# A change to a kernel

A Trainium2 kernel in raw Bass. Each change is traced through the code before it is run; then its result is given, and at the end why.

## The inputs

From the reference program:

~~~python
kernel_name = 'mk_adj_resnorm_d1_adj_r2_423bc6'
~~~

The reference program's inputs, by name, type and shape:

~~~text
x: float32 [16, 512, 384]
adj: float32 [16, 512, 512]
L0_gnn_wq: float32 [384, 384]
L0_gnn_bq: float32 [384]
L0_gnn_wk: float32 [384, 384]
L0_gnn_bk: float32 [384]
L0_gnn_wv: float32 [384, 384]
L0_gnn_bv: float32 [384]
L0_gnn_wo: float32 [384, 384]
L0_gnn_bo: float32 [384]
L0_gnn_w1: float32 [384, 1536]
L0_gnn_b1: float32 [1536]
L0_gnn_w2: float32 [1536, 384]
L0_gnn_b2: float32 [384]
L0_gnn_alpha1: float32 [384]
L0_gnn_gamma1: float32 [384]
L0_gnn_alpha2: float32 [384]
L0_gnn_gamma2: float32 [384]
~~~

## The kernel

This version passes the check below. Parts that the changes do not touch are left out, as marked.

~~~python
from contextlib import ExitStack
import concourse.bass as bass
from concourse import mybir
FP32 = mybir.dt.float32
FP32R = mybir.dt.float32r
ALU = mybir.AluOpType
ACT = mybir.ActivationFunctionType
P = 128
B, N, D = 16, 512, 384
H = 8
DH = D // H
F = 1536
TT = N // P
KT = D // P
JT = F // P
LAST = B - 1
EPS_RMS = 1e-6
# ... lines 18 to 25 stand in the diff
        out.append((t, f - t * P, f - h * DH, n))
        f += n
# ... lines 28 to 48 stand in the diff
assert len(SHARED_USES) % 2 == 0
def left_out(step, b):
    if not isinstance(b, int):
# ... lines 52 to 54 left out
    return b == LAST and step in PROLOGUE_USES
def batch_of(step, b):
    if step == "pv7":
# ... lines 58 to 73 stand in the diff
def pair_at(b, p):
    return b + p // PAIRS, p % PAIRS // 2, p % 2
def pairs_of(b, p):
    if isinstance(b, int) and not 0 <= b + p // PAIRS < B:
        return []
    return [pair_at(b, p)]
def wait_past(eng, sem, value):
    if isinstance(value, int) and value <= 0:
        return
    eng.wait_ge(sem, value)
def wait_apart(eng, sem, value, passed):
    if isinstance(value, int):
        wait_past(eng, sem, value)
    else:
        eng.compute_val(value)
        eng.wait_ge(passed, 1)
        eng.wait_ge(sem, value)
class Shared:
    def __init__(self, nc, stack):
        def sb(name, shape, dt=FP32):
            return stack.enter_context(nc.sbuf_tensor(name, shape, dt))
        def sem(name):
            return stack.enter_context(nc.semaphore(name))
        self.nc = nc
        self.wo_hi = sb("wo_hi", [P, KT, D], FP32R)
        self.wo_lo = sb("wo_lo", [P, KT, D], FP32R)
        self.ctx_raw = sb("ctx_raw", [P, CTX_PARTS, N])
# ... lines 101 to 107 stand in the diff
        self.x1 = self.rows[:, :].rearrange("p (t d) -> p t d", t=TT)
        self.w1_hi = self.weights_hi[:, :].rearrange("p (k f) -> p k f", k=KT)
        self.w1_lo = self.weights_lo[:, 0:KT * F].rearrange("p (k f) -> p k f", k=KT)
        self.ident = sb("ident", [P, P])
# ... lines 112 to 121 left out
        self.consts_ready = sem("consts_ready")
        self.consts_loaded = sem("shared_consts_loaded")
# ... lines 124 to 143 left out
    def store_context(self, sp, ctx_dram, b, h):
        sp.wait_ge(self.ctx_staged, H * b + h + 1)
# ... lines 146 to 151 left out
    def invert_sums(self, dve, b, part):
        dve.wait_ge(self.ctx_loaded, DMA * (b + 1))
        wait_past(dve, self.ctx_divided, KT * b)
        cols = slice(part * P, (part + 1) * P)
        self.nc.vector.reciprocal(self.inv_sum[:, cols], self.ctx_raw[:, KT, cols]).then_inc(self.sum_inverted, 1)
# ... lines 157 to 166 left out
    def context_high(self, act, ctx_hi, b, k):
        act.wait_ge(self.ctx_divided, KT * b + k + 1)
        wait_past(act, self.wo_ready, TT * b)
        self.nc.scalar.activation(ctx_hi[:, k, :], self.ctx_raw[:, k, :], ACT.Identity,
                                  bias=self.bv_c[:, k:k + 1]).then_inc(self.ctx_hi_done, 1)
    def context_low(self, dve, ctx_hi, ctx_lo, b, k):
        dve.wait_ge(self.ctx_hi_done, KT * b + k + 1)
        self.nc.vector.scalar_tensor_tensor(out=ctx_lo[:, k, :], in0=self.ctx_raw[:, k, :],
                                            scalar=self.bv_c[:, k:k + 1], in1=ctx_hi[:, k, :].bitcast(FP32),
                                            op0=ALU.add, op1=ALU.subtract).then_inc(self.ctx_split, 1)
# ... lines 177 to 191 left out
    def first_power(self, pool, b, t):
        wait_apart(pool, self.squared1, TT * b + t + 1, self.consts_ready)
        pool.tensor_scalar(self.mean_sq[:, t:t + 1], self.sum_sq[:, t:t + 1], 1.0 / D, EPS_RMS,
                           ALU.mult, ALU.add).then_inc(self.mean1_ready, 1)
        pool.wait_ge(self.mean1_ready, TT * b + t + 1)
        pool.tensor_tensor(self.rms[:, t:t + 1], self.mean_sq[:, t:t + 1], self.minus_half[:, t:t + 1], ALU.pow)\
            .then_inc(self.rms1_ready, 1)
    def first_scale(self, dve, b, t):
        dve.wait_ge(self.rms1_ready, TT * b + t + 1)
        self.nc.vector.scalar_tensor_tensor(out=self.x1[:, t, :], in0=self.x1[:, t, :], scalar=self.rms[:, t:t + 1],
                                            in1=self.alpha1_b[:, :], op0=ALU.mult, op1=ALU.mult)\
            .then_inc(self.scaled1, 1)
    def add_gamma(self, pool, b, t):
        pool.wait_ge(self.scaled1, TT * b + t + 1)
        pool.tensor_tensor(self.x1[:, t, :], self.x1[:, t, :], self.gamma1_b[:, :], ALU.add)\
            .then_inc(self.x1_ready, 1)
    def project_out(self, bank, ctx_hi, ctx_lo, t):
        toks = slice(t * P, (t + 1) * P)
# ... lines 210 to 224 left out
    def x1T_high(self, act, bank, b, k):
        act.wait_ge(self.x1_transposed, KT * b + k + 1)
        self.nc.scalar.activation(self.in_hi[:, k, :], bank[:, :], ACT.Copy).then_inc(self.x1T_hi_done, 1)
# ... lines 228 to 231 left out
def attention_phase(nc, shared, x, xT, adj, wq, bqT, wk, bkT, wv, bvT, wo, bo, w1, b1T, alpha1, gamma1,
                    ctx_dram):
    ctx = ExitStack()
    with ctx:
        def sb(name, shape, dt=FP32):
            return ctx.enter_context(nc.sbuf_tensor(name, shape, dt))
        def pb(name, shape):
            return ctx.enter_context(nc.psum_tensor(name, shape, FP32))
        def sem(name):
            return ctx.enter_context(nc.semaphore(name))
# ... lines 242 to 254 stand in the diff
        probs = sb("probs", [P, 8, N])
        pT_hi = sb("pT_hi", [P, 2, TT, TT, P], FP32R)
        pT_lo = sb("pT_lo", [P, 2, TT, TT, P], FP32R)
        ctx_stage = shared.ctx_stage
        bq_c = sb("bq_c", [P, KT])
# ... lines 260 to 267 stand in the diff
        xT_loaded = sem("xT_loaded")
        adj_loaded = [sem(f"adj_loaded{i}") for i in range(2)]
        adj_first_loaded = [sem(f"adj_first_loaded{i}") for i in range(2)]
        consts_ready = shared.consts_ready
# ... lines 272 to 274 left out
        xT_split = sem("xT_split")
        proj_ready = sem("proj_ready")
# ... lines 277 to 282 stand in the diff
        scores_ready = sem("scores_ready")
        logits_ready = sem("logits_ready")
        exp_done = sem("exp_done")
        transposed = sem("transposed")
        pT_hi_done = sem("pT_hi_done")
        pT_lo_done = sem("pT_lo_done")
# ... lines 289 to 292 left out
        w1_hi_done = sem("w1_hi_done")
        w1_lo_done = sem("w1_lo_done")
        bq_scaled = sem("bq_scaled")
        wo_loaded = sem("wo_loaded")
        wo_hi_done = sem("wo_hi_done")
# ... lines 298 to 320 stand in the diff
        @block.sync
        def _(sp):
# ... lines 323 to 330 left out
            def load_adj_pair(b, pair):
                wait_apart(sp, logits_ready, score_no(b - 1, H - 1, 2 * pair + 1), consts_loaded)
                load_adj(adj_s[:, 2 * pair:2 * pair + 2, :], b, pair, adj_loaded[pair])
            def stack_projection(b, kind, t, earlier):
# ... lines 335 to 352 stand in the diff
            def load_ahead():
                for tile, vector in ((shared.bv_c, bvT), (shared.b1_c, b1T), (shared.bo_b, bo.partition_broadcast(P)),
# ... lines 355 to 373 stand in the diff
                    shared.load_context(sp, ctx_dram, 1)
            def batch(b, last=False):
                for p in range(PAIRS):
                    if p == 0 and not last:
                        sp.wait_ge(xT_split, KT * (b + 1))
                        load_xT(b + 1)
                    if p == 1 and not last:
                        wait_apart(sp, logits_ready, score_no(b, 0, TT - 1), consts_loaded)
# ... lines 382 to 386 left out
                    if p == 3 and isinstance(b, int) and b == LAST - 1:
                        for par in range(2):
# ... lines 389 to 396 stand in the diff
                    for of, h, _ in context_at(b, p):
                        shared.store_context(sp, ctx_dram, of, h)
            wide = probs[:, :, :].rearrange("p a n -> p (a n)")
            for i, (n, w) in enumerate((("q", wq), ("k", wk), ("v", wv))):
                sp.dma_start(wide[:, i * KT * D:(i + 1) * KT * D].rearrange("p (k n) -> p k n", k=KT),
                             w.rearrange("(k p) n -> p k n", p=P)).then_inc(w_loaded[n], DMA)
                if n == "q":
                    load_xT(0)
                    sp.dma_start(bq_c[:, :], bqT).then_inc(consts_loaded, DMA)
                    sp.dma_start(bk_c[:, :], bkT).then_inc(consts_loaded, DMA)
# ... lines 407 to 418 left out
        def _(pool):
            def xT_low(b, k):
# ... lines 421 to 453 stand in the diff
            pool.wait_ge(consts_ready, 3)
            pool.affine_select(out=ident[:, :], in_=ident[:, :], compare_op=ALU.not_equal, fill=1.0,
                               base=0, pattern=[[-1, P]], channel_multiplier=1).then_inc(consts_ready, 1)
            for k in range(KT):
                xT_low(0, k)
            pool.wait_ge(wo_loaded, DMA)
            pool.tensor_copy(shared.wo_hi[:, :, :], wo_raw).then_inc(wo_hi_done, 1)
# ... lines 461 to 470 stand in the diff
        def _(act):
# ... lines 472 to 490 stand in the diff
                wait_past(act, pv_ready, H * b)
                nc.scalar.activation(v_s[:, kt, :, 0:DH],
                                     ps_g[shared_bank(f"v{kt}")][:, 0:D].rearrange("p (h d) -> p h d", h=H),
                                     ACT.Copy)\
                  .then_inc(v_hi_done, 1)
            def exponent(b, h, qt):
                at = ring(h, qt)
# ... lines 498 to 508 stand in the diff
                wait_past(act, ctx_stored[h % 2], DMA * (H // 2 * b + h // 2))
# ... lines 510 to 544 stand in the diff
            act.wait_ge(consts_ready, 4)
            act.wait_ge(bq_scaled, 1)
            def prologue_hi(step):
                project_hi(0, step[0], int(step[1]), shared_bank(step, prologue=True))
            for step in PROLOGUE_USES[:2]:
                prologue_hi(step)
            for kt in range(TT):
# ... lines 552 to 560 stand in the diff
                batch(b)
            batch(LAST, last=True)
            act.wait_ge(shared.wo_ready, TT)
            for k in range(KT):
                shared.x1T_high(act, x1T_banks[k], 0, k)
            stage_context(LAST, H - 1)
# ... lines 567 to 573 stand in the diff
                                               op0=ALU.add, op1=ALU.subtract).then_inc(proj_lo, 1)
            def v_lo(b, kt):
                dve.wait_ge(v_hi_done, TT * b + kt + 1)
# ... lines 577 to 602 stand in the diff
                    if step in WO_STEPS:
                        t = WO_STEPS.index(step)
# ... lines 605 to 636 stand in the diff
                w_raw = wide[:, i * KT * D:(i + 1) * KT * D]
                dve.wait_ge(w_loaded[n], DMA)
                if n == "q":
                    nc.vector.tensor_scalar(w_raw, w_raw, DH ** -0.5, None, ALU.mult).then_inc(w_step, 1)
# ... lines 641 to 647 left out
                if n == "k":
                    dve.wait_ge(consts_loaded, 2 * DMA)
# ... lines 650 to 655 left out
            for step in PROLOGUE_USES[:2]:
                prologue_lo(step)
            for kt in range(TT):
# ... lines 659 to 666 stand in the diff
                batch(b)
            batch(LAST - 1)
# ... lines 669 to 672 left out
        def _(pe):
            def wait_for_bank(step, b):
                user, of = use_before(step, b)
                kind, no = user[:-1], int(user[-1])
                if kind == "v":
                    pe.wait_ge(v_lo_done, TT * of + no + 1)
                elif kind == "pv":
                    pe.wait_ge(ctx_staged, H * of + no + 1)
                elif isinstance(of, int) and of == B:
                    pe.wait_ge(shared.resid1_ready, WO_STEPS.index(user) + 1)
                else:
                    pe.wait_ge(proj_lo, proj_no(of, kind, no))
            def three_passes(out, pairs, done, split=None):
# ... lines 686 to 693 left out
                last.then_inc(done, 1)
            def project(kind, t, bank, first=False):
                cols = slice(t * P, (t + 1) * P)
                three_passes(ps_g[bank][:, :],
                             [((w_hi[kind][:, k, cols], w_lo[kind][:, k, cols]),
                               (xT_hi[:, k, :], xT_lo[:, k, :])) for k in range(KT)], proj_ready,
                             split=xT_split if first else None)
            def project_v(kt):
                toks = slice(kt * P, (kt + 1) * P)
# ... lines 703 to 732 stand in the diff
                    for part, pT in enumerate((pT_hi[:, h % 2], pT_lo[:, h % 2])):
                        last = nc.tensor.matmul(out, lhsT=v_head, rhs=pT[:, :, kt, :],
                                                start=(kt == 0 and part == 0), stop=(kt == TT - 1 and part == 1))
                last.then_inc(pv_ready, 1)
            def project_out_at(p):
                for step in SIDE.get(p, []):
                    if step in WO_STEPS:
                        t = WO_STEPS.index(step)
                        wait_for_bank(step, LAST)
                        if t == 0:
# ... lines 743 to 766 stand in the diff
                step = PROLOGUE_USES[i]
# ... lines 768 to 775 left out
            pe.wait_ge(consts_ready, 4)
            pe.wait_ge(w_ready["v"], 1)
            for kt in range(TT):
                if kt < 2:
                    pe.wait_ge(proj_lo, kt + 1)
                else:
                    pe.wait_ge(v_lo_done, kt - 1)
# ... lines 783 to 791 stand in the diff
                batch(b)
# ... lines 793 to 799 stand in the diff
    with ctx:
        def sb(name, shape, dt=FP32):
            return ctx.enter_context(nc.sbuf_tensor(name, shape, dt))
        def pb(name, shape):
            return ctx.enter_context(nc.psum_tensor(name, shape, FP32))
        def sem(name):
            return ctx.enter_context(nc.semaphore(name))
# ... lines 807 to 837 left out
        consts_loaded = sem("consts2_loaded")
        consts_ready = shared.consts_ready
# ... lines 840 to 864 left out
        CHUNKS = []
# ... lines 866 to 873 left out
        def _(sp):
            def rows(ap):
                return ap.rearrange("(t p) d -> p t d", p=P)
            def load_chunk(i):
                buf, src, _, _ = CHUNKS[i]
                sp.dma_start(buf.rearrange("p (j d) -> p j d", d=D), src).then_inc(chunk_loaded[i], DMA)
# ... lines 880 to 884 left out
            def batch(b, first=False, two_more=True, last=False):
                if two_more and not first:
                    wait_apart(sp, ctx_split, KT * (b + 2), consts_loaded)
                    shared.load_context(sp, ctx_dram, b + 2)
                if not first:
                    for t in (TT - 2, TT - 1):
                        store(b - 1, t)
                    wait_apart(sp, out_stored, DMA * TT * b, consts_loaded)
                    load_z_rows(b)
                if not last:
                    wait_apart(sp, xb2_ready, TT * (b + 1), consts_loaded)
                    wait_apart(sp, x1_transposed, KT * (b + 1), consts_loaded)
                    shared.load_x1_rows(sp, x, b + 1)
                if first:
                    sp.wait_ge(chunk_lo, 2)
                    load_z_rows(b)
                    for par in range(2):
                        sp.wait_ge(shared.ctx_stored[par], DMA * B * H // 2)
# ... lines 903 to 920 left out
        def _(pool):
# ... lines 922 to 972 left out
        def _(act):
# ... lines 974 to 1016 left out
        def _(dve):
            def split_chunk(i):
                buf, _, hi, lo = CHUNKS[i]
# ... lines 1020 to 1094 left out
        def _(pe):
# ... lines 1096 to 1109 left out
            def batch(b, first=False, two_more=True, last=False):
# ... lines 1111 to 1123 left out
                for t in range(TT):
                    wait_past(pe, resid2_ready, TT * b + t + 1 - 2)
                    toks = slice(t * P, (t + 1) * P)
                    n = 0
                    for j in range(JT):
                        if t == 0:
                            pe.wait_ge(h_lo_done, JT * b + j + 1)
                        for lhsT, rhs in ((h_hi[:, j, toks], w2_hi[:, j, :]), (h_hi[:, j, toks], w2_lo[:, j, :]),
                                          (h_lo[:, j, toks], w2_hi[:, j, :])):
                            end = nc.tensor.matmul(ps_y[t % 2][:, 0:D], lhsT=lhsT, rhs=rhs, start=(n == 0),
# ... lines 1134 to 1147 left out
        shared = Shared(nc, stack)
        attention_phase(nc, shared, x, xT, adj, wq, bqT, wk, bkT, wv, bvT, wo, bo, w1, b1T, alpha1, gamma1, ctx_dram)
        feed_forward_phase(nc, shared, x, ctx_dram, w2, b2, alpha2, gamma2, out)
def kernel(x, adj, **layer):
# ... lines 1152 to 1170 left out
    for name, a in ins:
        arrays[f"in_{name}"] = _np.ascontiguousarray(a)
        args.append(nc.dram_tensor(f"in_{name}", a.shape, mybir.dt.from_np(a.dtype), kind="ExternalInput").ap())
    args.append(nc.dram_tensor("out_0", (B, N, D), FP32, kind="ExternalOutput").ap())
# ... lines 1175 to 1177 left out
~~~

## The check

Each version is built for the chip and then run in the instruction-level simulator with its race detector on. The run must end, and the outputs must be finite and agree with the reference within bounds. A version can fail by a data race, a semaphore race, a deadlock, NaN or inf, wrong values, a read of memory that it has not written, or a refusal by the build. The simulator fills memory that was never written with NaN and refuses most reads of bytes that still belong to an earlier tile. The race detector takes semaphore waits and drains, with what follows from them, as order. Queue order serves between TensorE's matmuls and transposes, except in the row-tile case below; on another engine it does not order a compute instruction's write after an earlier compute instruction's read, whatever the distance. It also counts as data races, when nothing orders them, two engines on one PSUM bank and 32-partition quadrant, reads included; two matmuls from different row tiles of one tiling mode into one bank and quadrant; and two Pool instructions in which different Q7 cores both read or both write the same 16 partitions, the cores being counted from each operand's start partition. A wait on an engine's compute instruction covers its earlier compute instructions. Most reads of SBUF or PSUM bytes last written under another tensor's name are refused, padding included.

## Change 1, to the kernel above

~~~diff
--- before.py
+++ after.py
@@ -18,8 +18,8 @@
 EPS_LN = 1e-5
 BIG = 3.0e38
 DMA = 16
-def pieces_of_head(h):
-    out, f, end = [], h * DH, (h + 1) * DH
+def pieces_of_head(h, first=0, past=DH):
+    out, f, end = [], h * DH + first, h * DH + past
     while f < end:
         t = f // P
         n = min(end, (t + 1) * P) - f
@@ -28,21 +28,43 @@
     return out
 def heads_of_tile(t):
     return [h for h in range(H) if any(p[0] == t for p in pieces_of_head(h))]
+WIDE = 2 * DH + 32
+TAIL = 32
+TAIL_ROWS = DH - TAIL
+GROUP = 32
+OWN = 1
+COPIED = (0, 2, 3)
+HIGH, LOW = 0, 1
+STACKS = {"q": [(HIGH, 0, 0, DH), (HIGH, DH, 0, DH), (LOW, 2 * DH, 0, TAIL), (LOW, None, TAIL, DH)],
+          "k": [(HIGH, 0, 0, DH), (LOW, DH, 0, DH), (HIGH, 2 * DH, 0, TAIL)]}
+assert WIDE == P and OWN * GROUP == TAIL
+def stacks_of(kind, t):
+    out = []
+    for h in heads_of_tile(t):
+        for part, row, first, past in STACKS[kind]:
+            for tile, src, dim, n in pieces_of_head(h, first, past):
+                if tile == t:
+                    out.append((h, part, None if row is None else row + dim - first, src, n))
+    return out
+def tail_heads(t):
+    return [h for h in range(H) if pieces_of_head(h, TAIL, DH)[0][0] == t]
 LO = 64
 V_COLS = LO + DH
 ROWS = 16
 assert H * ROWS == P and DH == KT * ROWS and LO == DH + ROWS
 CTX_PARTS = V_COLS // ROWS
-STACK_DMAS = [2 * len(heads_of_tile(t)) for t in range(KT)]
+STACK_DMAS = {kind: [len(stacks_of(kind, t)) for t in range(KT)] for kind in "qk"}
 PAIRS = 2 * H
-AHEAD = 3
-SIDE = {0: ["k2"], 1: ["v0", "v1"], 2: ["v2", "v3"], 6: ["q0"], 8: ["k0"], 10: ["q1"], 12: ["k1"], 14: ["q2"]}
-XT_AT = (2, 3, 4)
+AHEAD = 2
+SIDE = {1: ["v0", "v1"], 2: ["v2", "v3"], 4: ["k2"], 7: ["q0"], 8: ["k0"], 10: ["q1"], 12: ["k1"], 14: ["q2"]}
+XT_AT = {5: (0, 1), 6: (2,)}
 PROLOGUE_USES = ["q0", "k0", "q1", "k1", "q2"]
 VALUES = ["v0", "v1", "v2", "v3"]
-PARTS_HI = {"q": (0, 2), "k": (0,)}
 WO_STEPS = ["q0", "k0", "q1", "k1"]
 W1_PARTS = 2
+W1_ORDER = (0, 3, 1, 2, 4, 5)
+W1_AT = {3: 2, 5: 3, 8: 4, 10: 5}
+SCALE_AT = {11: (0,), 13: (1,), 14: (2, 3)}
 W1_COLS = F // W1_PARTS
 PROJECTIONS = [f"{kind}{t}" for t in range(KT) for kind in "qk"]
 SHARED_USES = [s for p in range(PAIRS) for s in ([f"pv{(p // 2 - 1) % H}"] if p % 2 else []) + SIDE.get(p, [])]
@@ -58,16 +80,15 @@
         return b - 1
     return b + 1 if step in PROLOGUE_USES else b
 def shared_bank(step, prologue=False):
-    return (PROLOGUE_USES if prologue else SHARED_USES).index(step) % 2
+    return PROLOGUE_USES.index(step) % 2 if prologue else (SHARED_USES.index(step) + 1) % 2
 def use_before(step, b):
     at = SHARED_USES.index(step)
     for s in SHARED_USES[at % 2:at:2][::-1]:
         if not left_out(s, b) or b == LAST and s in WO_STEPS:
             return s, batch_of(s, b)
     if isinstance(b, int) and b == 0:
-        return PROLOGUE_USES[at % 2::2][-1], 0
+        return PROLOGUE_USES[shared_bank(step)::2][-1], 0
     s = [s for s in SHARED_USES[at % 2::2] if not left_out(s, b - 1)][-1]
-    assert shared_bank(WO_STEPS[0]) != shared_bank("pv7") == shared_bank("pv6")
     return s, batch_of(s, b - 1)
 def steps_of(p, b, kinds):
     return [(s, s[:-1], int(s[-1])) for s in SIDE.get(p, []) if s[:-1] in kinds and not left_out(s, b)]
@@ -101,7 +122,7 @@
         self.inv_sum = sb("inv_sum", [P, N])
         self.ctx_stage = sb("ctx_stage", [P, 2, N])
         self.weights_hi = sb("weights_hi", [P, KT * F], FP32R)
-        self.weights_lo = sb("weights_lo", [P, 3 * KT * D + 3 * N], FP32R)
+        self.weights_lo = sb("weights_lo", [P, KT * F], FP32R)
         self.rows = sb("rows", [P, KT * N])
         self.in_hi = sb("in_hi", [P, KT, N], FP32R)
         self.in_lo = sb("in_lo", [P, KT, N], FP32R)
@@ -242,13 +263,13 @@
         size = KT * D
         w_hi, w_lo = ({n: whole[:, i * size:(i + 1) * size].rearrange("p (k d) -> p k d", k=KT)
                        for i, n in enumerate("qkv")} for whole in (shared.weights_hi, shared.weights_lo))
-        stage = {"q": shared.weights_lo[:, 3 * size:3 * size + 3 * N].rearrange("p (a n) -> p a n", a=3),
+        stage = {"q": shared.weights_lo[:, 3 * size:3 * size + 2 * N].rearrange("p (a n) -> p a n", a=2),
                  "k": shared.weights_hi[:, 3 * size:3 * size + 2 * N].rearrange("p (a n) -> p a n", a=2)}
         xT_raw = shared.rows[:, :].rearrange("p (k n) -> p k n", k=KT)
         xT_hi, xT_lo = shared.in_hi, shared.in_lo
-        w1_raw = sb("w1_raw", [P, 2, W1_COLS])
-        q_both = sb("q_both", [2 * DH, H, 2, N], FP32R)
-        k_hl = sb("k_hl", [2 * DH, H, N], FP32R)
+        wide_of = {"q": sb("q_wide", [WIDE, H, N], FP32R), "k": sb("k_wide", [WIDE, H, N], FP32R)}
+        tails = sb("tails", [P, H, N], FP32R)
+        q_tails = sb("q_tails", [P, H, P], FP32R)
         v_s = sb("v_s", [P, TT, H, V_COLS], FP32R)
         adj_s = sb("adj_s", [P, TT, N])
         adj_first = sb("adj_first", [P, TT, N])
@@ -260,8 +281,8 @@
         bk_c = sb("bk_c", [P, KT])
         ident = shared.ident
         neg_max = sb("neg_max", [P, 2 * TT])
-        ps_s = [pb(f"ps_s{i}", [P, N]) for i in range(2)]
-        ps_t = [pb(f"ps_t{i}", [P, 2, N]) for i in range(2)]
+        ps_s = [pb(f"ps_s{i}", [P, N]) for i in range(TT)]
+        ps_t = [pb(f"ps_t{i}", [P, N]) for i in range(2)]
         ps_g = [pb(f"ps_g{i}", [P, N]) for i in range(2)]
         w_loaded = {n: sem(f"w{n}_loaded") for n in "qkv"}
         consts_loaded = sem("consts_loaded")
@@ -277,6 +298,7 @@
         proj_hi = sem("proj_hi")
         proj_lo = sem("proj_lo")
         stacked = {n: [sem(f"{n}_stacked{t}") for t in range(KT)] for n in "qk"}
+        tails_copied = sem("tails_copied")
         v_ready = sem("v_ready")
         v_hi_done = sem("v_hi_done")
         v_lo_done = sem("v_lo_done")
@@ -298,23 +320,23 @@
         wo_split = sem("wo_split")
         wo_raw = shared.ctx_raw[:, 0:KT, 0:D]
         def w1_part(i):
-            spare = adj_first[:, 2 * (i % 2):2 * (i % 2) + 2, :].rearrange("p t n -> p (t n)")[:, 0:W1_COLS]
-            raw = spare if i in (2, 3) else w1_raw[:, i % 2, :]
+            half = 2 * (W1_ORDER.index(i) % 2)
+            raw = adj_first[:, half:half + 2, :].rearrange("p t n -> p (t n)")[:, 0:W1_COLS]
             k, cols = i // W1_PARTS, slice(i % W1_PARTS * W1_COLS, (i % W1_PARTS + 1) * W1_COLS)
             return raw, w1[k * P:(k + 1) * P, cols], shared.w1_hi[:, k, cols], shared.w1_lo[:, k, cols]
-        x1T_banks = [ps_s[0], ps_s[1], ps_g[shared_bank("q2")]]
+        x1T_banks = ps_s[0:KT]
         def score_no(b, h, qt):
             return H * TT * b + TT * h + qt + 1
         def ring(h, qt):
             return (TT * h + qt) % 8
-        def pair_no(b, h, pair):
-            return 2 * H * b + 2 * h + pair + 1
         def proj_at(kind, t):
             return PROJECTIONS.index(f"{kind}{t}")
         def proj_no(b, kind, t):
             return 2 * KT * b + proj_at(kind, t) + 1
-        def proj_hi_no(b, kind, t, parts):
-            return 3 * KT * b + sum(len(PARTS_HI[s[0]]) for s in PROJECTIONS[:proj_at(kind, t)]) + parts
+        def tails_no(b, h):
+            return 2 * len(COPIED) * (H * b + h + 1)
+        def tail(tile, g):
+            return tile[g * GROUP:g * GROUP + TAIL_ROWS]
         def context_at(b, p):
             return pairs_of(b, p - 2) if p % 2 else []
         block = ctx.enter_context(nc.Block())
@@ -335,18 +357,11 @@
                 if not isinstance(earlier, int) or earlier >= 0:
                     wait_apart(sp, scores_ready, score_no(earlier, heads_of_tile(t)[-1], TT - 1), consts_loaded)
                 wait_apart(sp, proj_lo, proj_no(b, kind, t), consts_loaded)
-                sp.wait_ge(proj_hi, proj_hi_no(b, kind, t, len(PARTS_HI[kind])))
-                for h in heads_of_tile(t):
-                    for tile, src, dst, n in pieces_of_head(h):
-                        if tile != t:
-                            continue
-                        for part, row in enumerate((dst, DH + dst)):
-                            if kind == "q":
-                                to = q_both[row:row + n, h, :, :]
-                                part_of = stage[kind][src:src + n, part:part + 2, :]
-                            else:
-                                to, part_of = k_hl[row:row + n, h, :], stage[kind][src:src + n, part, :]
-                            sp.dma_start(to.bitcast(FP32), part_of.bitcast(FP32)).then_inc(stacked[kind][t], DMA)
+                sp.wait_ge(proj_hi, proj_no(b, kind, t))
+                for h, part, row, src, n in stacks_of(kind, t):
+                    to = tail(tails, OWN)[:, h, :] if row is None else wide_of[kind][row:row + n, h, :]
+                    sp.dma_start(to.bitcast(FP32), stage[kind][src:src + n, part, :].bitcast(FP32))\
+                        .then_inc(stacked[kind][t], DMA)
             def load_w1(i):
                 raw, src, _, _ = w1_part(i)
                 sp.dma_start(raw, src).then_inc(w1_loaded[i], DMA)
@@ -355,19 +370,17 @@
                                      (shared.alpha1_b, alpha1.partition_broadcast(P)),
                                      (shared.gamma1_b, gamma1.partition_broadcast(P))):
                     sp.dma_start(tile[:, :], vector).then_inc(shared.consts_loaded, DMA)
-                load_w1(0)
-                load_w1(1)
             def seam(p):
                 if p == 0:
                     sp.wait_ge(xT_split, KT * B)
                     shared.load_x1_rows(sp, x, 0)
                     sp.wait_ge(logits_ready, score_no(LAST, 0, TT - 1))
-                    load_w1(2)
-                    load_w1(3)
-                if p in (4, 5):
-                    sp.wait_ge(w1_lo_done, p - 3)
-                    load_w1(p)
-                if p == 6:
+                    for i in W1_ORDER[0:2]:
+                        load_w1(i)
+                if p in W1_AT:
+                    sp.wait_ge(w1_lo_done, W1_AT[p] - 1)
+                    load_w1(W1_ORDER[W1_AT[p]])
+                if p == 8:
                     for par in range(2):
                         sp.wait_ge(ctx_stored[par], DMA * H)
                     sp.wait_ge(shared.ctx_split, KT)
@@ -389,8 +402,9 @@
                             sp.wait_ge(ctx_stored[par], DMA * H // 2)
                         sp.wait_ge(wo_split, 1)
                         shared.load_context(sp, ctx_dram, 0)
-                    if p in (11, 12) and not last:
-                        load_adj_pair(b + 1, p - 11)
+                    if p == 13 and not last:
+                        load_adj_pair(b + 1, 0)
+                        load_adj_pair(b + 1, 1)
                     for step, kind, t in steps_of(p - 1, b, "qk"):
                         of = batch_of(step, b)
                         stack_projection(of, kind, t, of - 1)
@@ -421,33 +435,67 @@
                 wait_apart(pool, xT_hi_done, KT * b + k + 1, consts_ready)
                 pool.tensor_tensor(xT_lo[:, k, :], xT_raw[:, k, :], xT_hi[:, k, :].bitcast(FP32),
                                    ALU.subtract).then_inc(xT_split, 1)
+            def copy_tails(b, h):
+                t = pieces_of_head(h, TAIL, DH)[0][0]
+                for kind in "qk":
+                    wait_apart(pool, stacked[kind][t], DMA * STACK_DMAS[kind][t] * (b + 1), consts_ready)
+                n = tails_no(b, h) - 2 * len(COPIED)
+                for g in COPIED:
+                    wait_past(pool, tails_copied, n)
+                    pool.nop(nofuse=True)
+                    pool.tensor_copy(tail(tails, g)[:, h, :], wide_of["k"][TAIL:DH, h, :]).then_inc(tails_copied, 1)
+                    pool.wait_ge(tails_copied, n + 1)
+                    pool.nop(nofuse=True)
+                    pool.tensor_copy(tail(q_tails, g)[:, h, :], tail(tails, OWN)[:, h, g * P:(g + 1) * P])\
+                        .then_inc(tails_copied, 1)
+                    n += 2
+            def behind_tails(b, h):
+                pool.wait_ge(tails_copied, tails_no(b, h))
             def split_w1(i):
                 raw, _, hi, lo = w1_part(i)
                 pool.wait_ge(w1_loaded[i], DMA)
                 pool.tensor_copy(hi, raw).then_inc(w1_hi_done, 1)
-                pool.wait_ge(w1_hi_done, i + 1)
+                pool.wait_ge(w1_hi_done, W1_ORDER.index(i) + 1)
                 pool.tensor_tensor(lo, raw, hi.bitcast(FP32), ALU.subtract).then_inc(w1_lo_done, 1)
             def batch(b):
-                for p in XT_AT:
-                    xT_low(b + 1, p - XT_AT[0])
+                behind_tails(b, H - 1 - len(tail_heads(KT - 1)))
+                for ks in XT_AT.values():
+                    for k in ks:
+                        xT_low(b + 1, k)
+                pool.wait_ge(xT_split, KT * (b + 2))
+                for h in tail_heads(KT - 1):
+                    copy_tails(b, h)
+                for t in range(KT - 1):
+                    for h in tail_heads(t):
+                        copy_tails(b + 1, h)
             def last_batch():
-                pool.wait_ge(proj_ready, proj_no(LAST, "k", 2))
+                pool.wait_ge(proj_ready, proj_no(LAST, "q", 2))
                 split_w1(0)
-                split_w1(1)
-                pool.wait_ge(v_ready, TT * B)
-                for kind in "qk":
-                    pool.wait_ge(stacked[kind][KT - 1], DMA * STACK_DMAS[KT - 1] * B)
-                split_w1(2)
-                split_w1(3)
                 pool.wait_ge(shared.consts_loaded, 5 * DMA)
                 shared.add_bo(pool, 0)
+                pool.wait_ge(v_ready, TT * B)
+                split_w1(3)
+                pool.wait_ge(w1_lo_done, 2)
+                copy_tails(LAST, H - 3)
+                behind_tails(LAST, H - 3)
+                pool.wait_ge(proj_ready, proj_no(LAST, "k", 2))
+                split_w1(1)
+                pool.wait_ge(w1_lo_done, 3)
+                copy_tails(LAST, H - 2)
+                behind_tails(LAST, H - 2)
+                split_w1(2)
+                pool.wait_ge(w1_lo_done, 4)
+                copy_tails(LAST, H - 1)
+                behind_tails(LAST, H - 1)
+                shared.first_power(pool, 0, 0)
                 split_w1(4)
+                shared.first_power(pool, 0, 1)
                 split_w1(5)
-                for t in range(TT):
-                    shared.first_power(pool, 0, t)
-                    if t > 0:
-                        shared.add_gamma(pool, 0, t - 1)
-                shared.add_gamma(pool, 0, TT - 1)
+                shared.first_power(pool, 0, 2)
+                shared.add_gamma(pool, 0, 0)
+                shared.first_power(pool, 0, 3)
+                for t in range(1, TT):
+                    shared.add_gamma(pool, 0, t)
             pool.memset(v_s[:, :, :, DH:LO].bitcast(FP32), 1.0).then_inc(consts_ready, 1)
             pool.memset(shared.minus_half[:, :], -0.5).then_inc(consts_ready, 1)
             pool.memset(ident[:, :], 0.0).then_inc(consts_ready, 1)
@@ -461,10 +509,15 @@
             pool.wait_ge(wo_hi_done, 1)
             pool.tensor_tensor(shared.wo_lo[:, :, :], wo_raw, shared.wo_hi[:, :, :].bitcast(FP32), ALU.subtract)\
                 .then_inc(wo_split, 1)
+            pool.wait_ge(wo_split, 1)
+            for t in range(KT - 1):
+                for h in tail_heads(t):
+                    copy_tails(0, h)
             batch(0)
             with pool.Fori(1, LAST - 1) as b:
                 batch(b)
             batch(LAST - 1)
+            behind_tails(LAST, H - 1 - len(tail_heads(KT - 1)))
             shared.divide_context(pool, 0)
             last_batch()
         @block.scalar
@@ -472,19 +525,15 @@
             def project_hi(b, kind, t, bank):
                 act.wait_ge(proj_ready, proj_no(b, kind, t))
                 if t > 0:
-                    act.wait_ge(stacked[kind][t - 1], DMA * STACK_DMAS[t - 1] * (b + 1))
+                    act.wait_ge(stacked[kind][t - 1], DMA * STACK_DMAS[kind][t - 1] * (b + 1))
                 else:
-                    wait_past(act, stacked[kind][KT - 1], DMA * STACK_DMAS[KT - 1] * b)
+                    wait_past(act, stacked[kind][KT - 1], DMA * STACK_DMAS[kind][KT - 1] * b)
                 bias = bq_c if kind == "q" else bk_c
                 nc.scalar.activation(stage[kind][:, 0, :], ps_g[bank][:, :], ACT.Identity,
                                      bias=bias[:, t:t + 1]).then_inc(proj_hi, 1)
-                if kind == "q":
-                    act.wait_ge(proj_hi, proj_hi_no(b, kind, t, 1))
-                    nc.scalar.activation(stage[kind][:, 2, :], stage[kind][:, 0, :].bitcast(FP32), ACT.Copy)\
-                      .then_inc(proj_hi, 1)
             def xT_high(b, k):
                 act.wait_ge(xT_loaded, DMA * (b + 1))
-                wait_past(act, v_ready, TT * b)
+                wait_past(act, proj_ready, 2 * KT * b)
                 nc.scalar.activation(xT_hi[:, k, :], xT_raw[:, k, :], ACT.Copy).then_inc(xT_hi_done, 1)
             def v_hi(b, kt):
                 act.wait_ge(v_ready, TT * b + kt + 1)
@@ -498,11 +547,11 @@
                 wait_apart(act, logits_ready, score_no(b, h, qt), consts_ready)
                 nc.scalar.activation(probs[:, at, :], probs[:, at, :], ACT.Exp, scale=-1.0,
                                      bias=neg_max[:, at:at + 1]).then_inc(exp_done, 1)
-            def pT_high(b, h, pair):
-                act.wait_ge(transposed, pair_no(b, h, pair))
+            def pT_high(b, h, qt):
+                act.wait_ge(transposed, score_no(b, h, qt))
                 wait_past(act, pv_ready, H * b + h - 1)
-                nc.scalar.activation(pT_hi[:, h % 2, 2 * pair:2 * pair + 2, :, :],
-                                     ps_t[pair][:, :, :].rearrange("p q (k i) -> p q k i", k=TT), ACT.Copy)\
+                nc.scalar.activation(pT_hi[:, h % 2, qt, :, :],
+                                     ps_t[qt % 2][:, :].rearrange("p (k i) -> p k i", k=TT), ACT.Copy)\
                   .then_inc(pT_hi_done, 1)
             def stage_context(b, h):
                 act.wait_ge(pv_ready, H * b + h + 1)
@@ -510,35 +559,41 @@
                 bank = shared_bank(f"pv{h}")
                 nc.scalar.activation(ctx_stage[0:V_COLS, h % 2, :], ps_g[bank][0:V_COLS, :], ACT.Copy)\
                   .then_inc(ctx_staged, 1)
-            def seam(p):
-                if p == 2:
+            def context(k):
+                if k == 0:
                     act.wait_ge(shared.consts_loaded, 5 * DMA)
-                    act.wait_ge(v_ready, TT * B)
-                if p in (2, 3, 4):
-                    shared.context_high(act, xT_hi, 0, p - 2)
+                    act.wait_ge(proj_ready, 2 * KT * B)
+                shared.context_high(act, xT_hi, 0, k)
             def first_square(p):
                 for step in SIDE.get(p - 1, []):
                     if step in WO_STEPS:
                         shared.first_square(act, 0, WO_STEPS.index(step))
+            def values_high(b, p):
+                for _, _, kt in steps_of(p, b, "v"):
+                    v_hi(b, kt)
             def batch(b, last=False):
                 for p in range(PAIRS):
-                    pT_high(b, p // 2, p % 2)
-                    for of, h, pair in pairs_of(b, p + AHEAD):
-                        exponent(of, h, 2 * pair)
-                        exponent(of, h, 2 * pair + 1)
+                    h, pair = p // 2, p % 2
+                    pT_high(b, h, 2 * pair)
+                    pT_high(b, h, 2 * pair + 1)
+                    if pair == 0:
+                        values_high(b, p)
                     if last:
                         first_square(p)
-                    for of, h, _ in context_at(b, p):
-                        stage_context(of, h)
-                    for step, kind, t in steps_of(p, b, ("v", "q", "k")):
-                        if kind == "v":
-                            v_hi(b, t)
+                    for of, ahead, half in pairs_of(b, p + AHEAD):
+                        exponent(of, ahead, 2 * half)
+                        exponent(of, ahead, 2 * half + 1)
+                    for of, done, _ in context_at(b, p):
+                        stage_context(of, done)
+                    if pair == 1:
+                        values_high(b, p)
+                    for step, kind, t in steps_of(p, b, ("q", "k")):
+                        project_hi(batch_of(step, b), kind, t, shared_bank(step))
+                    for k in XT_AT.get(p, ()):
+                        if last:
+                            context(k)
                         else:
-                            project_hi(batch_of(step, b), kind, t, shared_bank(step))
-                    if p in XT_AT and not last:
-                        xT_high(b + 1, p - XT_AT[0])
-                    if last:
-                        seam(p)
+                            xT_high(b + 1, k)
             for k in range(KT):
                 xT_high(0, k)
             act.wait_ge(consts_loaded, 2 * DMA)
@@ -552,9 +607,8 @@
                 v_hi(0, kt)
             for step in PROLOGUE_USES[2:-1]:
                 prologue_hi(step)
-            for p in range(AHEAD):
-                for qt in range(2 * (p % 2), 2 * (p % 2) + 2):
-                    exponent(0, p // 2, qt)
+            for qt in range(TT):
+                exponent(0, 0, qt)
             prologue_hi(PROLOGUE_USES[-1])
             batch(0)
             with act.Fori(1, LAST) as b:
@@ -567,7 +621,7 @@
         @block.vector
         def _(dve):
             def project_lo(b, kind, t, bank):
-                dve.wait_ge(proj_hi, proj_hi_no(b, kind, t, 1))
+                dve.wait_ge(proj_hi, proj_no(b, kind, t))
                 bias = bq_c if kind == "q" else bk_c
                 nc.vector.scalar_tensor_tensor(out=stage[kind][:, 1, :], in0=ps_g[bank][:, :],
                                                scalar=bias[:, t:t + 1], in1=stage[kind][:, 0, :].bitcast(FP32),
@@ -577,26 +631,24 @@
                 nc.vector.tensor_tensor(v_s[:, kt, :, LO:V_COLS],
                                         ps_g[shared_bank(f"v{kt}")][:, 0:D].rearrange("p (h d) -> p h d", h=H),
                                         v_s[:, kt, :, 0:DH].bitcast(FP32), ALU.subtract).then_inc(v_lo_done, 1)
-            def logits(b, h, pair):
-                for qt in (2 * pair, 2 * pair + 1):
-                    at = ring(h, qt)
+            def logits(b, h):
+                for qt in range(TT):
+                    at, pair = ring(h, qt), qt // 2
                     rows = adj_first[:, qt, :] if h == 0 else adj_s[:, qt, :]
                     wait_apart(dve, scores_ready, score_no(b, h, qt), consts_loaded)
                     if h == 0:
                         wait_apart(dve, adj_first_loaded[pair], DMA * (b + 1), consts_loaded)
                     elif h == 1:
                         wait_apart(dve, adj_loaded[pair], DMA * (b + 1), consts_loaded)
-                    wait_apart(dve, transposed, pair_no(b, h, pair) - 4, consts_loaded)
-                    nc.vector.tensor_tensor_reduce(out=probs[:, at, :], in0=ps_s[qt % 2][:, :],
+                    wait_apart(dve, transposed, score_no(b, h, qt) - 2 * TT, consts_loaded)
+                    nc.vector.tensor_tensor_reduce(out=probs[:, at, :], in0=ps_s[qt][:, :],
                                                    in1=rows, scale=-1.0, scalar=BIG,
                                                    op0=ALU.add, op1=ALU.min,
                                                    accum_out=neg_max[:, at:at + 1]).then_inc(logits_ready, 1)
-            def pT_low(b, h, pair):
-                dve.wait_ge(pT_hi_done, pair_no(b, h, pair))
-                s = slice(2 * pair, 2 * pair + 2)
-                nc.vector.tensor_tensor(pT_lo[:, h % 2, s, :, :].rearrange("p q k i -> p (q k i)"),
-                                        ps_t[pair][:, :, :].rearrange("p q n -> p (q n)"),
-                                        pT_hi[:, h % 2, s, :, :].rearrange("p q k i -> p (q k i)").bitcast(FP32),
+            def pT_low(b, h, qt):
+                dve.wait_ge(pT_hi_done, score_no(b, h, qt))
+                nc.vector.tensor_tensor(pT_lo[:, h % 2, qt, :, :].rearrange("p k i -> p (k i)"), ps_t[qt % 2][:, :],
+                                        pT_hi[:, h % 2, qt, :, :].rearrange("p k i -> p (k i)").bitcast(FP32),
                                         ALU.subtract).then_inc(pT_lo_done, 1)
             def first_norm(p):
                 for step in SIDE.get(p - 1, []):
@@ -605,32 +657,32 @@
                         if t == 0:
                             dve.wait_ge(shared.consts_loaded, 5 * DMA)
                         shared.first_residual(dve, ps_g[shared_bank(step)], 0, t)
-                        if t > 0:
-                            shared.first_scale(dve, 0, t - 1)
-                if p == PAIRS - 2:
-                    shared.first_scale(dve, 0, TT - 1)
+                for t in SCALE_AT.get(p, ()):
+                    shared.first_scale(dve, 0, t)
             def seam(p):
-                if p == 3:
+                if p == 6:
                     dve.wait_ge(shared.consts_loaded, 5 * DMA)
-                if p in (3, 4, 5):
-                    shared.context_low(dve, xT_hi, xT_lo, 0, p - 3)
+                for k in XT_AT.get(p - 1, ()):
+                    shared.context_low(dve, xT_hi, xT_lo, 0, k)
                 if p in (10, 12, 15):
                     shared.invert_sums(dve, 1, (10, 12, 15).index(p))
             def batch(b, last=False):
                 for p in range(PAIRS):
-                    for ahead in pairs_of(b, p + AHEAD):
-                        logits(*ahead)
+                    h, pair = p // 2, p % 2
+                    pT_low(b, h, 2 * pair)
+                    pT_low(b, h, 2 * pair + 1)
                     for step, kind, t in steps_of(p - 1, b, "qk"):
                         project_lo(batch_of(step, b), kind, t, shared_bank(step))
                     if last:
                         first_norm(p)
-                    pT_low(b, p // 2, p % 2)
-                    if p in (6, 8, 10, 12) and isinstance(b, int) and b == LAST - 1:
-                        shared.invert_sums(dve, 0, (p - 6) // 2)
-                    if last:
                         seam(p)
                     for _, _, kt in steps_of(p, b, "v"):
                         v_lo(b, kt)
+                    if pair == 0:
+                        for of, ahead, _ in pairs_of(b, p + AHEAD):
+                            logits(of, ahead)
+                    if p in (6, 8, 10, 12) and isinstance(b, int) and b == LAST - 1:
+                        shared.invert_sums(dve, 0, (p - 6) // 2)
             wide = probs[:, :, :].rearrange("p a n -> p (a n)")
             steps = 0
             for i, n in enumerate("qkv"):
@@ -659,8 +711,7 @@
                 v_lo(0, kt)
             for step in PROLOGUE_USES[2:-1]:
                 prologue_lo(step)
-            for p in range(AHEAD):
-                logits(0, p // 2, p % 2)
+            logits(0, 0)
             prologue_lo(PROLOGUE_USES[-1])
             batch(0)
             with dve.Fori(1, LAST - 1) as b:
@@ -703,30 +754,34 @@
                 three_passes(ps_g[shared_bank(f"v{kt}")][:, 0:D],
                              [((xT_hi[:, k, toks], xT_lo[:, k, toks]),
                                (w_hi["v"][:, k, :], w_lo["v"][:, k, :])) for k in range(KT)], v_ready)
-            def scores(b, h, qt):
-                if qt == 0:
-                    for t, *_ in pieces_of_head(h):
-                        pe.wait_ge(stacked["q"][t], DMA * STACK_DMAS[t] * (b + 1))
-                        pe.wait_ge(stacked["k"][t], DMA * STACK_DMAS[t] * (b + 1))
-                wait_past(pe, logits_ready, score_no(b, h, qt) - 2)
-                toks = slice(qt * P, (qt + 1) * P)
-                nc.tensor.matmul(ps_s[qt % 2][:, :], lhsT=q_both[:, h, 0, toks], rhs=k_hl[:, h, :],
-                                 start=True, stop=False)
-                nc.tensor.matmul(ps_s[qt % 2][:, :], lhsT=q_both[:, h, 1, toks], rhs=k_hl[:, h, :],
-                                 start=False, stop=True).then_inc(scores_ready, 1)
-            def transpose_probs(b, h, pair):
-                pe.wait_ge(exp_done, score_no(b, h, 2 * pair + 1))
-                wait_past(pe, pT_lo_done, pair_no(b, h, pair) - 2)
-                for j in range(2):
-                    for kt in range(TT):
-                        last = nc.tensor.transpose(ps_t[pair][:, j, kt * P:(kt + 1) * P],
-                                                   probs[:, ring(h, 2 * pair + j), kt * P:(kt + 1) * P],
-                                                   ident[:, :])
+            def scores(b, h):
+                for t, *_ in pieces_of_head(h):
+                    pe.wait_ge(stacked["q"][t], DMA * STACK_DMAS["q"][t] * (b + 1))
+                    pe.wait_ge(stacked["k"][t], DMA * STACK_DMAS["k"][t] * (b + 1))
+                pe.wait_ge(tails_copied, tails_no(b, h))
+                for qt in range(TT):
+                    wait_past(pe, logits_ready, score_no(b, h, qt) - TT)
+                    toks = slice(qt * P, (qt + 1) * P)
+                    nc.tensor.matmul(ps_s[qt][:, :], lhsT=wide_of["q"][:, h, toks], rhs=wide_of["k"][:, h, :],
+                                     start=True, stop=False)
+                for qt in range(TT):
+                    if qt == OWN:
+                        q_tail, k_tail = tail(tails, OWN)[:, h, qt * P:(qt + 1) * P], wide_of["k"][TAIL:DH, h, :]
+                    else:
+                        q_tail, k_tail = tail(q_tails, qt)[:, h, :], tail(tails, qt)[:, h, :]
+                    nc.tensor.matmul(ps_s[qt][:, :], lhsT=q_tail, rhs=k_tail,
+                                     start=False, stop=True).then_inc(scores_ready, 1)
+            def transpose_probs(b, h, qt):
+                pe.wait_ge(exp_done, score_no(b, h, qt))
+                wait_past(pe, pT_lo_done, score_no(b, h, qt) - 2)
+                for kt in range(TT):
+                    last = nc.tensor.transpose(ps_t[qt % 2][:, kt * P:(kt + 1) * P],
+                                               probs[:, ring(h, qt), kt * P:(kt + 1) * P], ident[:, :])
                 last.then_inc(transposed, 1)
             def attend(b, h):
                 if h == 0:
                     pe.wait_ge(v_lo_done, TT * b + TT)
-                pe.wait_ge(pT_lo_done, pair_no(b, h, 1))
+                pe.wait_ge(pT_lo_done, score_no(b, h, TT - 1))
                 out = ps_g[shared_bank(f"pv{h}")][0:V_COLS, :]
                 for kt in range(TT):
                     v_head = v_s[:, kt, h, :]
@@ -743,24 +798,30 @@
                             pe.wait_ge(wo_split, 1)
                             pe.wait_ge(shared.ctx_split, KT)
                         shared.project_out(ps_g[shared_bank(step)], xT_hi, xT_lo, t)
+            def project_values(b, p):
+                for step, _, kt in steps_of(p, b, "v"):
+                    wait_for_bank(step, b)
+                    project_v(kt)
             def batch(b, last=False):
                 for p in range(PAIRS):
-                    for of, h, pair in pairs_of(b, p + AHEAD):
-                        scores(of, h, 2 * pair)
-                        scores(of, h, 2 * pair + 1)
-                    transpose_probs(b, p // 2, p % 2)
-                    for of, h, _ in context_at(b, p):
-                        wait_for_bank(f"pv{h}", b)
-                        attend(of, h)
-                    for step, kind, t in steps_of(p, b, ("v", "q", "k")):
+                    h, pair = p // 2, p % 2
+                    transpose_probs(b, h, 2 * pair)
+                    transpose_probs(b, h, 2 * pair + 1)
+                    if pair == 0:
+                        project_values(b, p)
+                        for of, ahead, _ in pairs_of(b, p + AHEAD):
+                            scores(of, ahead)
+                    for of, done, _ in context_at(b, p):
+                        wait_for_bank(f"pv{done}", b)
+                        attend(of, done)
+                    if pair == 1:
+                        project_values(b, p)
+                    for step, kind, t in steps_of(p, b, ("q", "k")):
                         wait_for_bank(step, b)
-                        if kind == "v":
-                            project_v(t)
-                        else:
-                            of = batch_of(step, b)
-                            if t == 0 and kind == "q":
-                                pe.wait_ge(xT_split, KT * (of + 1))
-                            project(kind, t, shared_bank(step))
+                        of = batch_of(step, b)
+                        if t == 0 and kind == "q":
+                            pe.wait_ge(xT_split, KT * (of + 1))
+                        project(kind, t, shared_bank(step))
                     if last:
                         project_out_at(p)
             def prologue_project(i):
@@ -783,9 +844,7 @@
                 project_v(kt)
             for i in range(2, len(PROLOGUE_USES) - 1):
                 prologue_project(i)
-            for p in range(AHEAD):
-                for qt in range(2 * (p % 2), 2 * (p % 2) + 2):
-                    scores(0, p // 2, qt)
+            scores(0, 0)
             prologue_project(len(PROLOGUE_USES) - 1)
             batch(0)
             with pe.Fori(1, LAST) as b:
@@ -793,7 +852,7 @@
             batch(LAST, last=True)
             pe.wait_ge(logits_ready, score_no(LAST, H - 1, TT - 1))
             shared.transpose_x1(pe, x1T_banks, 0)
-            wait_for_bank("pv7", B)
+            assert shared_bank("pv7") == shared_bank(WO_STEPS[-1])
             attend(LAST, H - 1)
 def feed_forward_phase(nc, shared, x, ctx_dram, w2, b2, alpha2, gamma2, out):
     ctx = ExitStack()
~~~

### Trace

1. Hunks in order.
- `pieces_of_head` takes a dim range; `STACKS`, `stacks_of` and `tail_heads` are new; `AHEAD` 3→2; `SIDE`, `XT_AT`, `W1_ORDER`, `W1_AT` and `SCALE_AT` change.
- `shared_bank` and `use_before` shift parity.
- `weights_lo` shrinks; `w1_raw`, `q_both` and `k_hl` give way to `q_wide`, `k_wide`, `tails` and `q_tails`.
- PSUM: four `ps_s`, two one-bank `ps_t`, two `ps_g`; x1 transposes move to `ps_s[0:3]`.
- SP: stacking, w1 and adjacency loads. Pool: `copy_tails`, `behind_tails`, new `last_batch`.
- ACT, DVE, PE: order inside a pair; `proj_hi` rises once per projection; transposes count per qt; the final bank wait becomes an assert.

2. Space. Removed per partition: `w1_raw` 6144, `q_both` 32768, `k_hl` 16384, `weights_lo` 4992→4608 words = 1536; total 56832. Added: 3·16384 + 4096 = 53248. The total falls 3584 bytes. PSUM is 4+2+2 = 8 banks. The q stage ends at 3456+1024 = 4480, inside 4608.

3. Is the product complete? Wide rows 0-47 give q_hi·k_hi, 48-95 q_hi·k_lo, 96-127 q_lo·k_hi for dims 0-31. The tail gives q_lo[32:48]·k_hi[32:48]: for qt 1, `tails[32:48]` with `wide_of["k"][32:48]`; for 0, 2, 3, copies at 0, 64, 96. Only lo·lo is missing, which is tiny. Head 2 splits at dim 32 (f=96..128..144); its tail is in tile 1, and `row + dim - first` places both pieces. All tails are whole 16-row pieces: `tail_heads` = [0,1], [2,3,4], [5,6,7].

4. Are the tail matmuls legal? Both operands start at the same partition, 0/32/64/96, with 16 rows, which the tensor-engine page of the Trainium skill allows as row tiles. Each row tile writes its own bank `ps_s[qt]`, so no two row tiles of one mode share a bank. The wide matmul uses the whole array, another mode, and its `start=True` clears the bank; the tail adds. The same page has matmuls finishing in program order, so the `scores_ready` increments are ordered.

5. Who writes tail bytes, and is reuse ordered? `copy_tails` waits `stacked[q]` and `stacked[k]` of the tail tile; PE waits `tails_copied` ≥ 6(8b+h+1). Rewriting in batch b+1 begins with SP waiting `scores_ready` of the last head of tile t: heads 2, 5, 7. That covers every tail head of the tile, and those scores had waited for the copies. Pool overwrites `q_tails` only after those DMAs. Closed. The unused 16 rows of each group are never read.

6. Do Q7 cores clash? A copy starting at 32 is done by core 0, while a full-width instruction has core 2 on 32-47, so mixed work needs waits. Prologue: `pool.wait_ge(wo_split, 1)` precedes the copies. In `batch`, `behind_tails(b, 4)` precedes `xT_low`, and `xT_split ≥ 3(b+2)` precedes the copies. Before `divide_context`, `behind_tails(LAST, 4)`. In `last_batch`, waits `w1_lo_done` 2, 3, 4 precede copies 5, 6, 7, each followed by `behind_tails` before full-width work. Within copies each step waits on the one before. All transitions are covered.

7. Does Pool's serial order deadlock? In batch b, copies for heads 5-7 follow `xT_low(b+1)`. ACT makes xT_hi at p=5, 6 once `proj_ready ≥ 6(b+1)`, met by k2 at p=4. PE needs tail 5 at p=8, tail 6 at p=10. Copies (b+1,0) need k0, projected at p=8 and stacked at p=9; PE uses them at p=14. Head 2 of the next batch, used at p=2, needs k1 from p=12, stacked at p=13. SP's adjacency load at p=13 waits for logits(b,7), made at p=12. No cycle.

8. Stage reuse. ACT q1 at p=10 waits stacked q0 (SP p=8); q2 at p=14 waits stacked q1 (SP p=11). `proj_hi` now matches `proj_no`, since ACT issues in `PROJECTIONS` order with 5 in the prologue and k2 at p=4.

9. ps_g parity. Uses run pv7, v0, v1, v2, v3, pv0, k2, pv1, pv2, q0, k0, pv3, q1, pv4, k1, pv5, q2, pv6: 18, banks from 1 alternating. Issue order matches, as at p=1 (pv7, v0, v1) and p=7 (pv2, q0). First trip: what is excluded at b=0 rests on left-out lines; if pv7 and the values are excluded, pv0 (bank 0) waits on prologue q2 (bank 0) and k2 waits on k1, bank 1. Later, pv7 waits q2 and v0 waits pv6. At LAST, q1 waits for k0's residual through the `of == B` branch.

10. Does the dropped `wait_for_bank("pv7", B)` expose bank 1? The last other user is project_out t=3, read by the residual. The transposes before `attend` need x1, which exists only after residual, scale and gamma. The waiting lines of `transpose_x1` are left out, but `x1_ready` follows `resid1_ready`. `ps_s` is free through `logits_ready` of (LAST,7,3).

11. Scores and softmax. PE even p: transposes 0, 1 of head h, then scores h+1 waiting logits of head h. DVE logits wait `transposed ≥ score_no − 8`, exactly the ring of eight slots. `ps_t[qt%2]` waits `pT_lo_done ≥ score_no − 2`. `pT_hi` at head h waits attend h−2, issued at p=2h−1, before p=2h. At p=1 v1 waits pv7 staged; ACT stages it after exponents whose logits were made at p=0.

12. w1. Parts are 768 columns: 0 lies in q weights (q2 of LAST was projected), 3 in v (waits `v_ready` 64), 1 and 2 in q/k (wait k2), 4 and 5 in v and stages (after stacked tile 2 waits in `copy_tails(LAST, 5)`). Split order 0,3,1,2,4,5 equals `W1_ORDER`, so `index+1` is right. Loads at p=3, 5, 8, 10 wait 1, 2, 3, 4 and reuse alternating halves of `adj_first`. SP p=5 waits for split 3, which needs values but not k2; p=8 waits for split 1, after tail 5 was stacked at p=5.

13. LAST norms. context_high at p=5, 6, context_low at p=6, 7; PE needs `ctx_split` at the end of p=7. Residuals fall at DVE p=8, 9, 11, 13; scales at 11, 13, 14 need first_power, after splits 2, 4 and 5, loaded by p=10. SP p=8 loads context 1 after `ctx_split` 3, and DVE inverts at 10. No cycle.

14. Weighing. No printed line leads to a fault. The riskiest new access is Pool's cross-core copy into `tails` and `q_tails`, closed by Pool's `wo_split`, `xT_split` and `w1_lo_done` waits before the copies, by `tails_copied` on both Pool and PE and by SP's `scores_ready` wait; next is row-tile accumulation, closed by one bank per row tile. Residual doubt is in left-out lines, including SP's prologue order. The forecast is a pass.

Verdict before the run: it passes the check (chance of passing: 80 in 100).

### Result

The version passed the check. It also gave the right result on a Trainium2 chip.

## Why change 1 passed

A near version failed with a data race:

~~~text
RaceCondition: Serialization hazard (Pool instruction with Q7 core 2 reading SBUF partitions 32-47 then Pool instruction with Q7 core 0 reading SBUF partitions 32-47): the earlier instruction is Pool instruction #14 and engine Pool is only synchronized with Pool instructions through #13 when the current instruction issues; two Q7 cores both reading, or both writing, the same 16 SBUF partitions at the same time can corrupt data and hang the Pool engine (seen on trn2 hardware). Make the Pool engine wait for the earlier instruction's completion before it issues the current one.
Earlier instruction:
[cut]
~~~

From that version to this one:

~~~diff
--- before.py
+++ after.py
@@ -440,8 +440,16 @@
                 for kind in "qk":
                     wait_apart(pool, stacked[kind][t], DMA * STACK_DMAS[kind][t] * (b + 1), consts_ready)
+                n = tails_no(b, h) - 2 * len(COPIED)
                 for g in COPIED:
+                    wait_past(pool, tails_copied, n)
+                    pool.nop(nofuse=True)
                     pool.tensor_copy(tail(tails, g)[:, h, :], wide_of["k"][TAIL:DH, h, :]).then_inc(tails_copied, 1)
+                    pool.wait_ge(tails_copied, n + 1)
+                    pool.nop(nofuse=True)
                     pool.tensor_copy(tail(q_tails, g)[:, h, :], tail(tails, OWN)[:, h, g * P:(g + 1) * P])\
                         .then_inc(tails_copied, 1)
+                    n += 2
+            def behind_tails(b, h):
+                pool.wait_ge(tails_copied, tails_no(b, h))
             def split_w1(i):
                 raw, _, hi, lo = w1_part(i)
@@ -451,7 +459,9 @@
                 pool.tensor_tensor(lo, raw, hi.bitcast(FP32), ALU.subtract).then_inc(w1_lo_done, 1)
             def batch(b):
+                behind_tails(b, H - 1 - len(tail_heads(KT - 1)))
                 for ks in XT_AT.values():
                     for k in ks:
                         xT_low(b + 1, k)
+                pool.wait_ge(xT_split, KT * (b + 2))
                 for h in tail_heads(KT - 1):
                     copy_tails(b, h)
@@ -466,10 +476,16 @@
                 pool.wait_ge(v_ready, TT * B)
                 split_w1(3)
+                pool.wait_ge(w1_lo_done, 2)
                 copy_tails(LAST, H - 3)
+                behind_tails(LAST, H - 3)
                 pool.wait_ge(proj_ready, proj_no(LAST, "k", 2))
                 split_w1(1)
+                pool.wait_ge(w1_lo_done, 3)
                 copy_tails(LAST, H - 2)
+                behind_tails(LAST, H - 2)
                 split_w1(2)
+                pool.wait_ge(w1_lo_done, 4)
                 copy_tails(LAST, H - 1)
+                behind_tails(LAST, H - 1)
                 shared.first_power(pool, 0, 0)
                 split_w1(4)
@@ -494,4 +510,5 @@
             pool.tensor_tensor(shared.wo_lo[:, :, :], wo_raw, shared.wo_hi[:, :, :].bitcast(FP32), ALU.subtract)\
                 .then_inc(wo_split, 1)
+            pool.wait_ge(wo_split, 1)
             for t in range(KT - 1):
                 for h in tail_heads(t):
@@ -501,4 +518,5 @@
                 batch(b)
             batch(LAST - 1)
+            behind_tails(LAST, H - 1 - len(tail_heads(KT - 1)))
             shared.divide_context(pool, 0)
             last_batch()
~~~

The easiest place to break was Pool. `tensor_copy(tail(tails, g)[:, h, :], wide_of["k"][TAIL:DH, h, :])` reads partitions 32-47 from an operand starting at 32, so Q7 core 0 reads them. Full-width Pool work gives the same partitions to core 2. The rule, from the check's text and the message, is that two Pool instructions may not have different cores both reading or both writing the same 16 partitions unless a wait that covers the earlier one's completion, or an explicit drain, separates them.

The near version's message shows exactly core 2 and then core 0 reading partitions 32-47. It names only #14, so the pair is likely the prologue's `wo_lo` subtraction followed by the first tail copy. The passing version puts `pool.wait_ge(wo_split, 1)` between them. The other transitions are closed the same way:
- `pool.wait_ge(xT_split, KT * (b + 2))` stands before the copies in `batch`.
- The `w1_lo_done` waits for 2, 3 and 4 stand before the copies in `last_batch`.
- `behind_tails` stands before each return to full-width work.

The near version lacks all of these waits at once; removing any one of them alone, the `wo_split` wait included, is not run.

The other new risk is the row tiles. Tail matmuls from rows 0, 32, 64 and 96 write `ps_s[0]` to `ps_s[3]`, so no two row tiles share a bank.

The trace in hindsight. Step 6 decided it. It set core 0 against core 2 on partitions 32-47 and named the wait at each change between narrow and full-width work, which is the hazard the near version's message reports. Step 4 closed the row-tile risk.

Recounted: 56832 bytes removed against 53248 added, 18 shared-bank uses, and 6 tail copies per head.

Steps 9 and 10 leaned on left-out lines, namely what `left_out` excludes at batch 0 and the waits inside `transpose_x1`. The pass settles for this build that neither causes a race or a hang in the simulator. The right result on the chip is reported separately.

To carry over. When a change adds Pool instructions whose operands start above partition 0 beside full-width Pool work, count the Q7 cores from each start partition and find a completion wait at every switch, in both directions.
